# A change to a kernel

A Trainium2 kernel in raw Bass. Each change is traced through the code before it is run; then its result is given, and at the end why.

## The inputs

From the reference program:

~~~python
kernel_name = 'mk_perceiver_d1_seqx_r4_7192e1'
~~~

The reference program's inputs, by name, type and shape:

~~~text
x: float32 [8, 64, 256]
ctx_1024: float32 [8, 1601, 256]
L0_xattn_Wq: float32 [256, 256]
L0_xattn_bq: float32 [256]
L0_xattn_Wk: float32 [256, 256]
L0_xattn_bk: float32 [256]
L0_xattn_Wv: float32 [256, 256]
L0_xattn_bv: float32 [256]
L0_xattn_Wo: float32 [256, 256]
L0_xattn_bo: float32 [256]
L0_attn_Wq: float32 [256, 256]
L0_attn_bq: float32 [256]
L0_attn_Wk: float32 [256, 256]
L0_attn_bk: float32 [256]
L0_attn_Wv: float32 [256, 256]
L0_attn_bv: float32 [256]
L0_ffn_centroids: float32 [8, 256]
L0_ffn_routing_bias: float32 [8]
L0_ffn_Wfc_r: float32 [8, 1024, 256]
L0_ffn_Wproj_r: float32 [8, 256, 1024]
L0_ffn_Wfc_sh: float32 [2, 1024, 256]
L0_ffn_Wproj_sh: float32 [2, 256, 1024]
~~~

## The kernel

This version passes the check below. Parts that the changes do not touch are left out, as marked.

~~~python
from contextlib import ExitStack
import concourse.bass as bass
from concourse import mybir
ALU = mybir.AluOpType
ACT = mybir.ActivationFunctionType
AX_X = mybir.AxisListType.X
F32 = mybir.dt.float32
F32R = mybir.dt.float32r
U32 = mybir.dt.uint32
P = 128
D = 256
C = D // P
B, SQ, KV = 8, 64, 1601
T = B // 2
N = B * SQ
F = 1024
J = F // P
SHARED, ROUTED, TOP = 2, 8, 2
# ... lines 19 to 27 left out
OVER = (TOP * N - ROUTED) // P
SLOTS = ROUTED + OVER
DIRECT = 2
RING = 4
LEAD = 3
HALF = N // 2
UNITS = 2 * SHARED * J
# ... lines 35 to 40 left out
def plan():
# ... lines 42 to 55 left out
    order += [("T", t, 0), ("probT", late), ("T", t, 1), ("mixT", c), ("T", t, 2), ("z", late), ("T", t, 3),
# ... lines 57 to 59 left out
              ("W", t, 11, KT), ("lead", 1), ("split", 6), ("probT", c), ("lead", 2), ("split", 7), ("unit", 0),
              ("mixT", t), ("z", c), ("unit", 1),
              ("proj", t), ("norm3", c),
              ("unit", 2), ("norm2", t), ("split", 8), ("unit", 3), ("xn3T", c), ("xn2T", t),
              ("split", 9), ("unit", 4), ("tq", t), ("split", 10), ("unit", 5), ("sc", t), ("split", 11), ("unit", 6),
              ("exp2", t), ("v", t), ("unit", 7), ("split", 12), ("split", 13), ("probT", t), ("route", 0),
# ... lines 66 to 79 stand in the diff
        def sem(name):
            return whole.enter_context(nc.semaphore(name))
        ident = sb("ident", [P, P])
        mask = sb("mask", [P, P])
        neghalf = sb("neghalf", [P, T])
        tri = sb("tri", [P, P])
        ones = sb("ones", [P, P])
# ... lines 87 to 98 stand in the diff
        cq = sb("cq", [P, T])
        stats = sb("stats", [P, T, 6])
        mv = sb("mv", [P, T, 2])
        veps = sb("veps", [P, T])
        rstd = sb("rstd", [P, T])
# ... lines 104 to 116 left out
        idxf = sb("idxf", [P, T, TOP])
        hot = sb("hot", [P, TOP, T, ROUTED])
        gat = sb("gat", [P, TOP, T, ROUTED])
        chosen = sb("chosen", [P, T, ROUTED])
        before = sb("before", [P, T, ROUTED])
        total = sb("total", [P, ROUTED])
        rank = sb("rank", [P, T, ROUTED])
# ... lines 124 to 126 left out
        after = sb("after", [P, OVER, ROUTED])
        expert_f = sb("expert_f", [P, SLOTS])
        expert_of = sb("expert_of", [P, SLOTS], U32)
        base = sb("base", [P, 2, ROUTED])
        row = sb("row", [P, T, ROUTED])
        first = sb("first", [P, T, ROUTED])
        rows_of_f = sb("rows_of_f", [P, TOP, T])
        rows_of = sb("rows_of", [P, TOP, T], U32)
        g2 = sb("g2", [P, TOP, T])
        gap = sb("gap", [P, T])
# ... lines 137 to 144 stand in the diff
        with ExitStack() as phase1:
            sb("room_for_expert0", [P, J, STEP_W], F32, phase1)
            ctx, ctxT = [None, None], [None, None]
            for i in range(2):
                ctx[i] = sb(f"ctx{i}", [P, 2, KT, D], F32, phase1)
# ... lines 150 to 156 left out
            wrow = sb("wrow", [P, 2, D + 1], F32, phase1)
            product = sb("product", [P, D], F32, phase1)
            qT = sb("qT", [P, C, N], F32, phase1)
# ... lines 160 to 170 left out
        with ExitStack() as shared_phase:
            raw[0] = sb("raw0", [P, J, STEP_W], F32, shared_phase)
            whi[0] = sb("whi0", [P, J, STEP_W], F32R, shared_phase)
            wlo[0] = sb("wlo0", [P, J, STEP_W], F32R, shared_phase)
            raw[1] = sb("raw1", [P, J, STEP_W], F32, shared_phase)
            whi[1] = sb("whi1", [P, J, STEP_W], F32R, shared_phase)
            wlo[1] = sb("wlo1", [P, J, STEP_W], F32R, shared_phase)
        ring, dhi, dlo = [None] * RING, [None, None], [None, None]
# ... lines 179 to 185 stand in the diff
        ring[1] = sb("ring1", [P, J, STEP_W])
        picked = sb("picked", [P, TOP, T, D])
        y_rows = sb("y_rows", [P, SLOTS, D])
        sb("rest_of_wlo1", [P, (2 * J * STEP_W - TOP * N // P * D) // D - SLOTS, D])
        ring[2] = sb("ring2", [P, J, STEP_W])
        ring[3] = sb("ring3", [P, J, STEP_W])
        dhi[0] = sb("dhi0", [P, J, D], F32R)
        dlo[0] = sb("dlo0", [P, J, D], F32R)
        xrowT = sb("xrowT", [P, C, P])
        token_no = sb("token_no", [P, N])
# ... lines 196 to 201 stand in the diff
        PT = 4
        PO = 6
        CHAIN = 7
        def chain_bank(t):
            return CHAIN if t < T - 1 else PT + 1
        V_BANKS = (PT, PT, 3, PT + 1)
        LATE_BANKS = (PO, 3, CHAIN, PT + 1)
        x_in, query_squares_in, squares_in, cols_in, rows_in = (
            sem("x_in"), sem("query_squares_in"), sem("squares_in"), sem("cols_in"), sem("rows_in"))
        ctx_in = [sem("ctx0_in"), sem("ctx1_in")]
# ... lines 212 to 218 stand in the diff
        fold_ps, fold_act, fold_dve = sem("fold_ps"), sem("fold_act"), sem("fold_dve")
        var_ready, rstd_ready = sem("var_ready"), sem("rstd_ready")
        xn1_ready, xT_ps, xT_sb, q_ps, q_sb = (
            sem("xn1_ready"), sem("xT_ps"), sem("xT_sb"), sem("q_ps"), sem("q_sb"))
        scores_ps, nb_ready, exp_done = sem("scores_ps"), sem("nb_ready"), sem("exp_done")
        probT_ps, probT_act, probT_dve = sem("probT_ps"), sem("probT_act"), sem("probT_dve")
        pv_ps, mix_ready, mixT_ps, mixT_sb = sem("pv_ps"), sem("mix_ready"), sem("mixT_ps"), sem("mixT_sb")
        proj_ps, x1_ready, xn2_ready, xn2T_ps, xn2T_sb = (
            sem("proj_ps"), sem("x1_ready"), sem("xn2_ready"), sem("xn2T_ps"), sem("xn2T_sb"))
        tq_ps, tq_sb, c2_sb = sem("tq_ps"), sem("tq_sb"), sem("c2_sb")
        sc2_ps, sm_ready, nb2_ready, prob2_ready = (
            sem("sc2_ps"), sem("sm_ready"), sem("nb2_ready"), sem("prob2_ready"))
        v_ps, v_sb, prob2T_ps, prob2T_sb = sem("v_ps"), sem("v_sb"), sem("prob2T_ps"), sem("prob2T_sb")
        z_ps, x2_ready, xn3_ready, xn3T_ps, xn3T_sb = (
            sem("z_ps"), sem("x2_ready"), sem("xn3_ready"), sem("xn3T_ps"), sem("xn3T_sb"))
        xh_ready, xl_ready = sem("xh_ready"), sem("xl_ready")
        route_ps, rz_ready, sig_ready, gap_ready, tanh_done = (
# ... lines 236 to 243 stand in the diff
        down_ps = sem("down_ps")
        results_zeroed, places_ready, combined_ps = sem("results_zeroed"), sem("places_ready"), sem("combined_ps")
# ... lines 246 to 253 stand in the diff
        y_ready, y_out = sem("y_ready"), sem("y_out")
        H_BANKS = (0, 1, 4)
        SHARED_BANK = 2
        SLOT_OUT_BANKS, SLOT_X_BANK = (4, 6), 5
        ROUTE_BANK, RANK_BANK = 6, 7
        ORDER = plan()
        NORMS = {item: 2 + n for n, item in enumerate(item for item in ORDER if item[0] in ("proj", "z"))}
        def unit_at(n):
            return (n // J) % SHARED, n % J, n // (SHARED * J)
        block = whole.enter_context(nc.Block())
        @block.sync
        def _(sp):
            sp.dma_start(squares[:, 0:2], squares_d[:, 0:2]).then_inc(query_squares_in, 16)
            sp.dma_start(cols[:, :, :], cols_d.rearrange("(c p) n -> p c n", p=P)).then_inc(cols_in, 16)
            def load_ctxT(t):
                if t >= 2:
                    sp.wait_ge(scores_ps, SCH * (t - 1))
                for half, part in enumerate((ctxT_start_d, ctxT_rest_d)):
                    sp.dma_start(ctxT[t % 2][half][:, :, :, :], part[t]).then_inc(ctxT_in[t % 2][half], 16)
            def load_ctx(t):
                if t >= 2:
                    sp.wait_ge(pv_ps, t - 1)
                sp.dma_start(ctx[t % 2][:, :, 0:KT - 1, :], ctx_d[t]).then_inc(ctx_in[t % 2], 16)
                sp.dma_start(ctx[t % 2][0:KREM, :, KT - 1, :], ctx_rest_d[t]).then_inc(ctx_in[t % 2], 16)
            load_ctxT(0)
            sp.dma_start(squares[:, 2:7], squares_d[:, 2:7]).then_inc(squares_in, 16)
            load_ctx(0)
            sp.dma_start(rows[:, :], rows_d.partition_broadcast(P)).then_inc(rows_in, 16)
# ... lines 282 to 285 left out
            load_ctx(T - 1)
            sp.dma_start(raw[0][:, :, :], experts_d[0]).then_inc(raw_in[0], 16)
            sp.wait_ge(pv_ps, T - 1)
            sp.wait_ge(scores_ps, SCH * (T - 1))
# ... lines 290 to 299 stand in the diff
            sp.wait_ge(pv_ps, T)
            load(2, 2)
            load(3, 3)
            sp.wait_ge(wlo_ready, J)
            load(0, 0)
            sp.wait_ge(wlo_ready, 2 * J)
            load(1, 1)
            slots_x = slot_x_d.rearrange("(s p) d -> p s d", p=P)
            def load_rows(b, slot):
                sp.dma_start(xrow[:, b, :], slots_x[:, bass.ds(slot, 1), :].rearrange("p s d -> p (s d)")
                             ).then_inc(xrow_in[b], 16)
            sp.wait_ge(scattered, 16 * TOP * T)
# ... lines 312 to 323 stand in the diff
                load(b, expert)
            with sp.Fori(1, SLOTS // RING) as turn:
                for b in range(RING):
                    feed(b, turn * RING + b)
            for b in range(SLOTS % RING):
                feed(b, SLOTS - SLOTS % RING + b)
            sp.wait_ge(y_rows_out, 16 * (SLOTS - DIRECT))
            results = results_d[0:TOP * N].rearrange("(k t p) d -> p k t d", k=TOP, p=P)
            for k in range(TOP):
                sp.dma_start(picked[:, k, :, :], results[:, k, :, :]).then_inc(picked_in[k], 16)
            for half in range(2):
                sp.wait_ge(y_ready, half + 1)
                sp.dma_start(out_d[half * HALF:(half + 1) * HALF, :].rearrange("(t p) d -> p t d", p=P),
                             xs[:, 2 * half:2 * half + 2, :]).then_inc(y_out, 16)
            sp.wait_ge(y_out, 16 * 2)
        @block.gpsimd
        def _(pool):
            own = [0]
            def link(ins):
                own[0] += 1
                ins.then_inc(pool_own, 1)
                pool.wait_ge(pool_own, own[0])
            pool.memset(neghalf[:, :], -0.5).then_inc(consts, 1)
            link(pool.memset(ident[:, :], 0.0))
            pool.affine_select(out=ident[:, :], in_=ident[:, :], compare_op=ALU.not_equal, fill=1.0, base=0,
                               pattern=[[-1, P]], channel_multiplier=1).then_inc(consts, 1)
            pool.memset(ones[:, :], 1.0).then_inc(consts, 1)
            link(pool.memset(mask[:, :], 0.0))
            link(pool.affine_select(out=mask[:, :], in_=mask[:, :], compare_op=ALU.is_ge, fill=MASKED, base=0,
                                    pattern=[[-1, P]], channel_multiplier=1))
            pool.memset(mask[SQ:P, 0:SQ], MASKED).then_inc(consts, 1)
            pool.wait_ge(consts, 4)
# ... lines 356 to 362 stand in the diff
            link(pool.iota(over_no[:, :, :], pattern=[[1, OVER], [0, ROUTED]], base=0, channel_multiplier=0,
# ... lines 364 to 375 stand in the diff
                      allow_small_or_imprecise_dtypes=True).then_inc(consts, 1)
            pool.wait_ge(consts, 7)
            pool.wait_ge(var_ready, 1)
            pool.tensor_tensor(rstd[:, :], veps[:, :], neghalf[:, :], ALU.pow).then_inc(rstd_ready, 1)
            for what, *args in ORDER:
                if what in ("proj", "z"):
                    t, = args
                    pool.wait_ge(var_ready, NORMS[what, t])
                    pool.tensor_tensor(rstd[:, t:t + 1], veps[:, t:t + 1], neghalf[:, t:t + 1], ALU.pow
                                       ).then_inc(rstd_ready, 1)
# ... lines 386 to 420 stand in the diff
                return pe.matmul(out, lhsT, rhs, start=first, stop=last)
            def fold(b, left, right):
                for m in range(C):
                    for k in range(C):
# ... lines 425 to 446 left out
            pe.wait_ge(consts, 7)
            for t in range(T):
                pe.wait_ge(xn1_ready, t + 1)
                for c in range(C):
                    ins = pe.transpose(bank(PT + t // 2, (t % 2) * D + c * P, P),
                                       xn[:, t, c * P:(c + 1) * P], ident[:, :])
# ... lines 453 to 533 left out
            def chain_xn2T(t):
                pe.wait_ge(xn2_ready, t + 1)
                for c in range(C):
                    ins = pe.transpose(bank(chain_bank(t), c * P, P), xn[:, t, c * P:(c + 1) * P], ident[:, :])
# ... lines 538 to 569 left out
            def chain_xn3T(t):
                pe.wait_ge(xn3_ready, t + 1)
# ... lines 572 to 619 left out
            def unit_down(n):
# ... lines 621 to 631 left out
                ins.then_inc(down_ps, 1)
            def unit_hidden(n):
# ... lines 634 to 637 left out
                pe.wait_ge(wlo_ready, J * e + j + 1)
                hidden(n, slice(half * HALF, (half + 1) * HALF))
            def unit(n):
# ... lines 641 to 643 left out
            def slot_rows(b, n):
                pe.wait_ge(xrow_in[b], 16 * n)
                for c in range(C):
                    ins = pe.transpose(bank(SLOT_X_BANK, c * P, P), xrow[:, b, c * P:(c + 1) * P], ident[:, :])
                ins.then_inc(xrowT_ps, 1)
# ... lines 649 to 665 left out
            def slot_down(slot, b, half):
                if half == 0:
                    pe.wait_ge(y_rows_ready, slot + 1)
# ... lines 669 to 675 left out
                if half == 1:
                    ins.then_inc(slot_down_ps, 1)
# ... lines 678 to 687 left out
            def slot_step(slot, b, n, last=False):
                slot_hidden(b, 1)
                after, n_after = (b + 1) % RING, n + (b + 1) // RING
                if not last:
                    slot_rows(after, n_after)
                slot_down(slot, b, 0)
# ... lines 694 to 697 left out
                slot_down(slot, b, 1)
            pe.wait_ge(gelu_done, UNITS)
            slot_start(0, 0, 1)
            with pe.Fori(0, SLOTS // RING) as turn:
                for b in range(RING):
                    slot_step(turn * RING + b, b, turn + 1)
            for b in range(SLOTS % RING):
                slot = SLOTS - SLOTS % RING + b
                slot_step(slot, b, SLOTS // RING + 1, last=slot == SLOTS - 1)
            combine(DIRECT - 1)
        @block.scalar
        def _(act):
            act.dma_start(xs[:, :, :], x_d.rearrange("(t p) d -> p t d", p=P)).then_inc(x_in, 16)
# ... lines 711 to 768 left out
            def split(q):
                e, j = q // J, q % J
# ... lines 771 to 774 left out
                if q == J:
                    act.wait_ge(pv_ps, T)
                split_high(j, e % 2)
            def stage(n):
# ... lines 779 to 783 left out
                if n >= LEAD:
                    act.wait_ge(down_ps, n - LEAD + 1)
                act.activation(hhi[:, n % LEAD, :], hraw[:, n % LEAD, :], ACT.Copy).then_inc(hhi_ready, 1)
            def unit(n):
                if n + LEAD < UNITS:
# ... lines 789 to 794 left out
            def gates():
                act.wait_ge(gap_ready, 1)
                act.activation(gap[:, :], gap[:, :], ACT.Tanh, scale=0.5).then_inc(tanh_done, 1)
            def split_down(b, half):
                steps = slice(4 * half, 4 * half + 4)
                act.activation(dhi[b % 2][:, steps, :], ring[b][:, steps, C * P:STEP_W], ACT.Copy
                               ).then_inc(dhi_ready, 1)
            def first_split_down(half):
                act.wait_ge(ring_in[0], 16)
                split_down(0, half)
# ... lines 805 to 811 left out
            mine = {"T": probT_copy, "exp": exps, "xn2T": xn2T_copy, "tq": tq_copy, "exp2": exp2,
                    "probT": prob2T_copy, "xn3T": xn3T_copy, "split": split, "unit": unit,
                    "lead": stage, "sigmoid": route, "gates": gates,
                    "slot_down": first_split_down}
            for what, *args in ORDER:
                if what in mine:
                    mine[what](*args)
            def slot_features(slot, half):
                act.wait_ge(slot_hidden_ps, 2 * slot + half + 1)
                act.activation(slot_h[:, half, :], bank(H_BANKS[half]), ACT.Gelu).then_inc(slot_gelu, 1)
                act.wait_ge(slot_gelu, 2 * slot + half + 1)
                act.activation(slot_hhi[:, half, :], slot_h[:, half, :], ACT.Copy).then_inc(slot_hhi_ready, 1)
# ... lines 824 to 830 stand in the diff
                slot_features(slot, 1)
                if not last:
                    after, n_after = (b + 1) % RING, n + (b + 1) // RING
                    act.wait_ge(ring_in[after], 16 * n_after)
                    split_down(after, 0)
                    slot_features(slot + 1, 0)
                    split_down(after, 1)
            slot_features(0, 0)
            with act.Fori(0, SLOTS // RING) as turn:
                for b in range(RING):
                    slot_step(turn * RING + b, b, turn + 1)
            for b in range(SLOTS % RING):
                slot = SLOTS - SLOTS % RING + b
                slot_step(slot, b, SLOTS // RING + 1, last=slot == SLOTS - 1)
                if b >= SLOTS % RING - DIRECT:
                    last_high(slot - (SLOTS - DIRECT), b)
        @block.vector
        def _(dve):
            own = [0]
            def link(ins):
                own[0] += 1
                ins.then_inc(dve_own, 1)
                dve.wait_ge(dve_own, own[0])
            def stats_of(t):
                link(dve.bn_stats(stats[:, t, :], xs[:, t, :]))
                link(dve.bn_aggr(mv[:, t, :], stats[:, t, :]))
# ... lines 857 to 866 stand in the diff
            for t in range(T):
                ins = dve.bn_stats(stats[:, t, :], xs[:, t, :])
            link(ins)
            for t in range(T):
                ins = dve.bn_aggr(mv[:, t, :], stats[:, t, :])
            link(ins)
            dve.tensor_scalar(veps[:, :], mv[:, :, 1], EPS, None, ALU.add).then_inc(var_ready, 1)
            dve.wait_ge(consts, 7)
            dve.wait_ge(cols_in, 16)
            def spread(n, col):
                for c in range(C):
                    ins = dve.tensor_scalar(bcast[:, n, c, :], ones[:, :], cols[:, c, col:col + 1], None, ALU.mult)
                ins.then_inc(bcast_ready, 1)
# ... lines 880 to 886 stand in the diff
            dve.tensor_scalar(vecs[:, 0:C], bank(1, D + 1, C), SCALE, None, ALU.mult).then_inc(fold_dve, 1)
            dve.wait_ge(fold_dve, 1)
            for t in range(T):
                link(q_dot_bk(cq[:, t:t + 1], t, 0))
            spread(1, XBV)
            spread(2, ABK)
            def max_chunk(t, ch):
                dve.wait_ge(scores_ps, SCH * t + ch + 1)
                ins = dve.tensor_reduce(cmax[:, ch:ch + 1], psum[:, scols(ch)], AX_X, ALU.max)
                if ch == SCH - 1:
                    link(ins)
                    link(dve.tensor_reduce(small[:, 0:1], cmax[:, :], AX_X, ALU.max))
                    link(dve.tensor_tensor(small[:, 1:2], small[:, 0:1], cq[:, t:t + 1], ALU.add))
                    if t >= 1:
                        dve.wait_ge(exp_done, SCH * t)
                    dve.tensor_tensor(nb[:, :], cq[:, t:t + 1], small[:, 1:2], ALU.subtract).then_inc(nb_ready, 1)
# ... lines 903 to 906 left out
            dve.tensor_tensor(mix[:, :], bank(PO, 0, D), rows[:, 0:D], ALU.add).then_inc(fold_dve, 1)
            def bias_folds():
                dve.wait_ge(fold_ps, 6)
                dve.tensor_scalar(vecs[:, C:2 * C], bank(CHAIN, D + 1, C), SCALE, None, ALU.mult).then_inc(fold_dve, 1)
                dve.tensor_scalar(wrow[:, 1, :], bank(CHAIN, 0, D + 1), SCALE, None, ALU.mult).then_inc(fold_dve, 1)
                dve.wait_ge(fold_dve, 2)
                for t in range(T):
                    ins = dve.tensor_tensor(xs[:, t, :], xs[:, t, :], mix[:, :], ALU.add)
# ... lines 915 to 920 left out
            def mix_scale(t):
                dve.wait_ge(exp_done, SCH * (t + 1))
                link(dve.tensor_reduce(small[:, 2:3], lsum[:, t % 2, :], AX_X, ALU.add))
                link(dve.reciprocal(linv[:, 0:1], small[:, 2:3]))
                dve.wait_ge(pv_ps, t + 1)
                dve.tensor_scalar(mix[:, :], bank(PO, 0, D), linv[:, 0:1], None, ALU.mult).then_inc(mix_ready, 1)
# ... lines 927 to 930 left out
            def x1_add(t):
                dve.wait_ge(proj_ps, t + 1)
                dve.tensor_tensor(xs[:, t, :], bank(chain_bank(t), 0, D), xs[:, t, :], ALU.add).then_inc(x1_ready, 1)
# ... lines 934 to 939 left out
            def softmax2(t):
                dve.wait_ge(sc2_ps, t + 1)
                dve.wait_ge(c2_sb, t + 1)
                dve.tensor_tensor(sm[:, :], bank(chain_bank(t), 0, P), mask[:, :], ALU.add).then_inc(sm_ready, 1)
                dve.wait_ge(sm_ready, t + 1)
                link(dve.tensor_reduce(small2[:, 0:1], sm[:, :], AX_X, ALU.max))
                link(dve.tensor_tensor(small2[:, 1:2], small2[:, 0:1], c2[:, :], ALU.add))
                dve.tensor_tensor(nb2[:, :], c2[:, :], small2[:, 1:2], ALU.subtract).then_inc(nb2_ready, 1)
            def v_copy(t):
                dve.wait_ge(v_ps, t + 1)
                dve.tensor_tensor(v2[:, :], bank(V_BANKS[t], 0, D), rows[:, D:2 * D], ALU.add).then_inc(v_sb, 1)
            def x2_add(t):
# ... lines 952 to 954 left out
                dve.scalar_tensor_tensor(xs[:, t, :], bank(LATE_BANKS[t], 0, D), linv[:, 1:2], xs[:, t, :],
                                         ALU.mult, ALU.add).then_inc(x2_ready, 1)
                dve.wait_ge(x2_ready, t + 1)
                stats_of(t)
# ... lines 959 to 965 stand in the diff
                dve.tensor_tensor(xl[:, :, tok], xT[:, :, tok], xh[:, :, tok].bitcast(F32), ALU.subtract
                                  ).then_inc(xl_ready, 1)
            def x1_stats(t):
                x1_add(t)
# ... lines 970 to 974 left out
            def split_low(q, j, w):
                dve.wait_ge(whi_ready, q + 1)
                dve.tensor_tensor(wlo[w][:, j, :], raw[w][:, j, :], whi[w][:, j, :].bitcast(F32), ALU.subtract
                                  ).then_inc(wlo_ready, 1)
            def stage(n):
                dve.wait_ge(hhi_ready, n + 1)
                dve.tensor_tensor(hlo[:, n % LEAD, :], hraw[:, n % LEAD, :], hhi[:, n % LEAD, :].bitcast(F32),
                                  ALU.subtract).then_inc(hlo_ready, 1)
            def unit(n):
                if n + LEAD < UNITS:
                    stage(n + LEAD)
            def route():
# ... lines 987 to 989 left out
                dve.tensor_tensor(rz[:, 1, :, :], z,
                                  rows[:, 2 * D:2 * D + ROUTED].unsqueeze(1).to_broadcast([P, T, ROUTED]),
                                  ALU.add).then_inc(rz_ready, 1)
            def top2():
                dve.wait_ge(sig_ready, 1)
                sgf = sg[:, :, :, :].rearrange("p a t e -> p (a t e)")
                link(dve.tensor_scalar(sgf, sgf, 1.0, None, ALU.add))
# ... lines 997 to 1004 left out
            def mark():
                link(dve.tensor_copy(idxf[:, :, :], idx8[:, :, 0:TOP]))
                for k in range(TOP):
                    ins = dve.tensor_tensor(hot[:, k, :, :], iota8[:, :, :],
                                            idxf[:, :, k:k + 1].to_broadcast([P, T, ROUTED]), ALU.is_equal)
                link(ins)
            def choices():
                link(dve.tensor_tensor(chosen[:, :, :], hot[:, 0, :, :], hot[:, 1, :, :], ALU.add))
                for t in range(1, T):
                    link(dve.tensor_tensor(before[:, t, :], before[:, t - 1, :], chosen[:, t - 1, :], ALU.add))
                dve.tensor_tensor(total[:, :], before[:, T - 1, :], chosen[:, T - 1, :], ALU.add
                                  ).then_inc(chosen_ready, 1)
            def place():
                dve.wait_ge(rank_ps, 1)
                dve.tensor_copy(rank[:, :, :].rearrange("p t e -> p (t e)"), bank(RANK_BANK, 0, T * ROUTED))
                link(dve.tensor_copy(count[:, :], bank(RANK_BANK, T * ROUTED, ROUTED)))
                link(dve.tensor_scalar(over[:, 0, :], count[:, :], P + 0.5, None, ALU.is_gt))
                for most in (2 * P, 3 * P):
                    link(dve.scalar_tensor_tensor(over[:, 0, :], count[:, :], most + 0.5, over[:, 0, :],
                                                  ALU.is_gt, ALU.add))
            def place_experts():
                link(dve.tensor_tensor_scan(over[:, 1, :], ones8[:, :], over[:, 0, :], 0.0, ALU.mult, ALU.add))
                link(dve.tensor_tensor(over[:, 2, :], over[:, 1, :], over[:, 0, :], ALU.subtract))
                link(dve.tensor_scalar(base[:, 0, :], over[:, 2, :], ROUTED - 1.0, float(P), ALU.add, ALU.mult))
                link(dve.tensor_tensor(base[:, 1, :], iota128[:, :], base[:, 0, :], ALU.subtract))
            def place_rows():
                link(dve.tensor_scalar(first[:, :, :], rank[:, :, :], P - 0.5, None, ALU.is_lt))
                link(dve.tensor_tensor(first[:, :, :], first[:, :, :],
                                       base[:, 1, :].unsqueeze(1).to_broadcast([P, T, ROUTED]), ALU.mult))
                link(dve.tensor_tensor(row[:, :, :], rank[:, :, :],
                                       base[:, 0, :].unsqueeze(1).to_broadcast([P, T, ROUTED]), ALU.add))
                link(dve.tensor_tensor(row[:, :, :], row[:, :, :], first[:, :, :], ALU.add))
            def place_tokens():
                for k in range(TOP):
                    ins = dve.tensor_tensor(gat[:, k, :, :], hot[:, k, :, :], row[:, :, :], ALU.mult)
                link(ins)
                link(dve.tensor_reduce(rows_of_f[:, :, :], gat[:, :, :, :], AX_X, ALU.add))
                dve.tensor_copy(rows_of[:, :, :], rows_of_f[:, :, :]).then_inc(rows_of_ready, 1)
            def tables():
                link(dve.tensor_tensor(after[:, :, :], over[:, 1, :].unsqueeze(1).to_broadcast([P, OVER, ROUTED]),
                                       over_no[:, :, :], ALU.is_le))
                link(dve.tensor_reduce(expert_f[:, ROUTED:SLOTS], after[:, :, :], AX_X, ALU.add))
                link(dve.tensor_scalar(expert_f[:, ROUTED:SLOTS], expert_f[:, ROUTED:SLOTS], ROUTED - 1.0, None,
# ... lines 1048 to 1054 stand in the diff
                link(dve.tensor_reduce(g2[:, :, :], gat[:, :, :, :], AX_X, ALU.add))
# ... lines 1056 to 1068 stand in the diff
                dve.tensor_tensor(dlo[b % 2][:, steps, :], ring[b][:, steps, C * P:STEP_W],
                                  dhi[b % 2][:, steps, :].bitcast(F32), ALU.subtract).then_inc(dlo_ready, 1)
            mine = {"T": probT_copy, "bias_folds": bias_folds, "S": max_chunk, "W": weigh, "mixT": mixT_copy, "proj": x1_stats,
                    "norm2": norm2, "norm3": norm3,
                    "tq": c2_dot, "sc": softmax2, "v": v_copy, "z": x2_add, "xn3T": split_x,
                    "split": lambda q: split_low(q, q % J, q // J % 2),
                    "unit": unit, "lead": stage, "sigmoid": route, "top2": top2,
# ... lines 1076 to 1082 stand in the diff
            def low_features(slot, half):
                dve.wait_ge(slot_hhi_ready, 2 * slot + half + 1)
                dve.tensor_tensor(slot_hlo[:, half, :], slot_h[:, half, :], slot_hhi[:, half, :].bitcast(F32),
                                  ALU.subtract).then_inc(slot_hlo_ready, 1)
            def add_picked(k):
                dve.wait_ge(picked_in[k], 16)
                link(dve.tensor_tensor(xs[:, :, :], xs[:, :, :], picked[:, k, :, :], ALU.add))
# ... lines 1090 to 1102 stand in the diff
                    low_features(slot + 1, 0)
                else:
                    for k in range(TOP):
                        add_picked(k)
                if direct is not None:
# ... lines 1108 to 1114 stand in the diff
                                      ALU.mult).then_inc(y_rows_ready, 1)
                if not last:
                    split_down(slot + 1, (b + 1) % RING, 1)
            dve.memset(c2[:, :], 0.0).then_inc(y_rows_ready, 2)
            low_features(0, 0)
            with dve.Fori(0, SLOTS // RING) as turn:
                for b in range(RING):
                    slot_step(turn * RING + b, b)
            for b in range(SLOTS % RING):
                slot = SLOTS - SLOTS % RING + b
                slot_step(slot, b, slot - (SLOTS - DIRECT) if slot >= SLOTS - DIRECT else None)
            for half in range(2):
                dve.wait_ge(combined_ps, 2 * (DIRECT - 1) + half + 1)
                flat = xs[:, 2 * half:2 * half + 2, :].rearrange("p t d -> p (t d)")
                dve.tensor_tensor(flat, bank(SHARED_BANK + half), flat, ALU.add).then_inc(y_ready, 1)
def kernel(**inputs):
    import numpy as np
    import concourse.bacc as bacc
    from concourse import mybir as mb
    from concourse.bass_utils import run_bass_kernel_spmd
    a = {k: np.asarray(v) for k, v in inputs.items()}
    def up(w):
        return w.reshape(-1, J, P, C, P).transpose(0, 4, 1, 3, 2).reshape(-1, P, J, C * P)
    def down(w):
        return w.reshape(-1, D, J, P).transpose(0, 3, 2, 1)
# ... lines 1140 to 1143 left out
    squares = np.concatenate([squares, beside[:, :, None]], axis=2)
# ... lines 1145 to 1147 left out
    arrays = {
        "x_in_dram": a["x"].reshape(N, D),
# ... lines 1150 to 1158 left out
        "experts_dram": np.concatenate([
            np.concatenate([up(a["L0_ffn_Wfc_sh"]), down(a["L0_ffn_Wproj_sh"])], axis=3),
            np.concatenate([up(a["L0_ffn_Wfc_r"]), down(a["L0_ffn_Wproj_r"])], axis=3)]),
    }
    arrays = {k: np.ascontiguousarray(v) for k, v in arrays.items()}
# ... lines 1164 to 1172 stand in the diff
~~~

## The check

Each version is built for the chip and then run in the instruction-level simulator with its race detector on. The run must end, and the outputs must be finite and agree with the reference within bounds. A version can fail by a data race, a semaphore race, a deadlock, NaN or inf, wrong values, a read of memory that it has not written, or a refusal by the build. The simulator fills memory that was never written with NaN and refuses most reads of bytes that still belong to an earlier tile. The race detector takes semaphore waits and drains, with what follows from them, as order. Queue order serves between TensorE's matmuls and transposes, except in the row-tile case below; on another engine it does not order a compute instruction's write after an earlier compute instruction's read, whatever the distance. It also counts as data races, when nothing orders them, two engines on one PSUM bank and 32-partition quadrant, reads included; two matmuls from different row tiles of one tiling mode into one bank and quadrant; and two Pool instructions in which different Q7 cores both read or both write the same 16 partitions, the cores being counted from each operand's start partition. A wait on an engine's compute instruction covers its earlier compute instructions. Most reads of SBUF or PSUM bytes last written under another tensor's name are refused, padding included.

## Change 1, to the kernel above

~~~diff
--- before.py
+++ after.py
@@ -66,14 +66,14 @@
               ("unit", 8), ("split", 14), ("z", t), ("route", 1), ("unit", 9), ("norm3", t), ("split", 15),
               ("route", 2), ("unit", 10), ("xn3T", t), ("unit", 11), ("route", 3), ("sigmoid", ),
               ("top2", ), ("indices", ),
-              ("unit", 12), ("hot", ), ("choices", ), ("unit", 13), ("unit", 14), ("unit", 15), ("rank", ),
+              ("unit", 12), ("hot", ), ("choices", ), ("gap", ), ("unit", 13), ("unit", 14), ("unit", 15), ("gates", ), ("rank", ),
               ("place", ), ("place_experts", ), ("unit", 16), ("place_rows", ), ("place_tokens", ),
-              ("unit", 17), ("tables", ), ("unit", 18), ("gap", ), ("unit", 19), ("gates", ), ("unit", 20),
+              ("unit", 17), ("tables", ), ("unit", 18), ("unit", 19), ("unit", 20),
               ("unit", 21), ("unit", 22), ("unit", 23)]
     order += [("unit", 24), ("slot_down", 0), ("unit", 25), ("unit", 26), ("slot_down", 1), ("unit", 27),
               ("unit", 28), ("unit", 29), ("unit", 30), ("unit", 31), ("slot_rows", )]
     return order
-def build(nc, x_d, ctx_d, ctx_rest_d, ctxT_start_d, ctxT_rest_d, squares_d, cols_d, rows_d, experts_d, out_d, slot_x_d, notes_d, results_d):
+def build(nc, x_d, ctx_d, ctx_rest_d, ctxT_start_d, ctxT_rest_d, squares_d, cols_d, rows_d, experts_d, out_d, slot_x_d, results_d):
     with ExitStack() as whole:
         def sb(name, shape, dt=F32, stack=whole):
             return stack.enter_context(nc.sbuf_tensor(name, shape, dt))
@@ -87,12 +87,12 @@
         iota8 = sb("iota8", [P, T, ROUTED])
         iota128 = sb("iota128", [P, ROUTED])
         over_no = sb("over_no", [P, OVER, ROUTED])
-        zeros = sb("zeros", [P, D])
+        empty_row = sb("empty_row", [P, D + 2])
         cols = sb("cols", [P, C, NCOLS])
         rows = sb("rows", [P, 2 * D + ROUTED])
         vecs = sb("vecs", [P, 2 * C])
         xs = sb("xs", [P, T, D])
-        xn = sb("xn", [P, T, D])
+        xn = sb("xn", [P, T, D + 2])
         xT = sb("xT", [P, C, N])
         xh = sb("xh", [P, C, N], F32R)
         xl = sb("xl", [P, C, N], F32R)
@@ -137,8 +137,6 @@
         hraw = sb("hraw", [P, LEAD, HALF])
         hhi = sb("hhi", [P, LEAD, HALF], F32R)
         hlo = sb("hlo", [P, LEAD, HALF], F32R)
-        notes = sb("notes", [P, TOP, T, 2])
-        blank_notes = sb("blank_notes", [P, SLOTS, 2])
         slot_notes = sb("slot_notes", [P, SLOTS, 2])
         result_row = sb("result_row", [P, SLOTS], U32)
         token_of = sb("token_of", [P, 2, DIRECT])
@@ -179,7 +177,7 @@
         ring[0] = sb("ring0", [P, J, STEP_W])
         dhi[1] = sb("dhi1", [P, J, D], F32R)
         dlo[1] = sb("dlo1", [P, J, D], F32R)
-        xrow = sb("xrow", [P, RING, D])
+        xrow = sb("xrow", [P, RING, D + 2])
         slot_h = sb("slot_h", [P, 2, BANK])
         slot_hhi = sb("slot_hhi", [P, 2, BANK], F32R)
         slot_hlo = sb("slot_hlo", [P, 2, BANK], F32R)
@@ -196,6 +194,7 @@
         places = sb("places", [P, DIRECT, N], F32R)
         last_hi = sb("last_hi", [P, DIRECT, D], F32R)
         last_lo = sb("last_lo", [P, DIRECT, D], F32R)
+        second = sb("second", [P, T, D + 2])
         psum = whole.enter_context(nc.psum_tensor("psum", [P, 8 * BANK], F32))
         def bank(b, lo=0, n=BANK):
             return psum[:, b * BANK + lo:b * BANK + lo + n]
@@ -212,7 +211,7 @@
         ctxT_in = [[sem("ctxT0_start_in"), sem("ctxT0_rest_in")], [sem("ctxT1_start_in"), sem("ctxT1_rest_in")]]
         raw_in = [sem("raw0_in"), sem("raw1_in")]
         ring_in = [sem(f"ring{b}_in") for b in range(RING)]
-        xrow_in, notes_in = [sem(f"xrow{b}_in") for b in range(RING)], sem("notes_in")
+        xrow_in = [sem(f"xrow{b}_in") for b in range(RING)]
         consts = sem("consts")
         pool_own, dve_own = sem("pool_own"), sem("dve_own")
         bcast_ready, warm_ready = sem("bcast_ready"), sem("warm_ready")
@@ -236,8 +235,8 @@
             sem("route_ps"), sem("rz_ready"), sem("sig_ready"), sem("gap_ready"), sem("tanh_done"))
         chosen_ready, rank_ps, expert_ready, rows_of_ready = (
             sem("chosen_ready"), sem("rank_ps"), sem("expert_ready"), sem("rows_of_ready"))
-        slots_zeroed, notes_blank, scattered, notes_ready, noted = (
-            sem("slots_zeroed"), sem("notes_blank"), sem("scattered"), sem("notes_ready"), sem("noted"))
+        slots_zeroed, scattered, second_ready, notes_ready, noted = (
+            sem("slots_zeroed"), sem("scattered"), sem("second_ready"), sem("notes_ready"), sem("noted"))
         whi_ready, wlo_ready = sem("whi_ready"), sem("wlo_ready")
         hidden_ps, gelu_done, hhi_ready, hlo_ready = (
             sem("hidden_ps"), sem("gelu_done"), sem("hhi_ready"), sem("hlo_ready"))
@@ -246,8 +245,8 @@
         last_hi_ready, last_lo_ready = sem("last_hi_ready"), sem("last_lo_ready")
         xrowT_ps, xrowT_sb, slot_hidden_ps, slot_gelu = (
             sem("xrowT_ps"), sem("xrowT_sb"), sem("slot_hidden_ps"), sem("slot_gelu"))
-        slot_down_ps, result_row_ready, y_rows_ready, y_rows_out = (
-            sem("slot_down_ps"), sem("result_row_ready"), sem("y_rows_ready"), sem("y_rows_out"))
+        slot_down_ps, y_rows_ready, y_rows_out = (
+            sem("slot_down_ps"), sem("y_rows_ready"), sem("y_rows_out"))
         slot_hhi_ready, slot_hlo_ready, dhi_ready, dlo_ready = (
             sem("slot_hhi_ready"), sem("slot_hlo_ready"), sem("dhi_ready"), sem("dlo_ready"))
         picked_in = [sem(f"picked{k}_in") for k in range(TOP)]
@@ -290,10 +289,9 @@
             sp.dma_start(raw[1][:, :, :], experts_d[1]).then_inc(raw_in[1], 16)
             sp.wait_ge(consts, 7)
             sp.dma_start(slot_x_d.rearrange("(s p) d -> p s d", p=P),
-                         zeros[:, :].unsqueeze(1).to_broadcast([P, SLOTS, D])).then_inc(slots_zeroed, 16)
-            sp.dma_start(notes_d.rearrange("(s p) n -> p s n", p=P), blank_notes[:, :, :]).then_inc(notes_blank, 16)
+                         empty_row[:, :].unsqueeze(1).to_broadcast([P, SLOTS, D + 2])).then_inc(slots_zeroed, 16)
             sp.dma_start(results_d[0:TOP * N].rearrange("(s p) d -> p s d", p=P),
-                         zeros[:, :].unsqueeze(1).to_broadcast([P, TOP * T, D])).then_inc(results_zeroed, 16)
+                         empty_row[:, 0:D].unsqueeze(1).to_broadcast([P, TOP * T, D])).then_inc(results_zeroed, 16)
             def load(b, expert):
                 sp.dma_start(ring[b][:, :, :], experts_d[bass.ds(expert + SHARED, 1)].rearrange("e p j w -> p (e j) w")
                              ).then_inc(ring_in[b], 16)
@@ -312,12 +310,10 @@
             sp.wait_ge(down_ps, UNITS - J)
             for b in range(RING):
                 load_rows(b, b)
-            sp.wait_ge(noted, 16 * TOP * T)
-            sp.dma_start(slot_notes[:, :, :], notes_d.rearrange("(s p) n -> p s n", p=P)).then_inc(notes_in, 16)
             sp.wait_ge(expert_ready, 1)
             def feed(b, slot):
                 expert = sp.value_load(expert_of[0:1, bass.ds(slot, 1)], min_val=0, max_val=ROUTED - 1)
-                sp.wait_ge(xrowT_ps, slot - RING + 1)
+                sp.wait_ge(noted, slot - RING + 1)
                 load_rows(b, slot)
                 sp.wait_ge(slot_hidden_ps, 2 * (slot - RING) + 2)
                 sp.wait_ge(dlo_ready, 2 * (slot - RING) + 2)
@@ -356,7 +352,9 @@
             link(pool.memset(tri[:, :], 1.0))
             pool.affine_select(out=tri[:, :], in_=tri[:, :], compare_op=ALU.is_ge, fill=0.0, base=-1,
                                pattern=[[1, P]], channel_multiplier=-1).then_inc(consts, 1)
-            pool.memset(zeros[:, :], 0.0).then_inc(consts, 1)
+            link(pool.memset(empty_row[:, :], 0.0))
+            pool.iota(empty_row[:, D:D + 1], pattern=[[0, 1]], base=TOP * N, channel_multiplier=1,
+                      allow_small_or_imprecise_dtypes=True).then_inc(consts, 1)
             pool.wait_ge(consts, 6)
             link(pool.iota(iota128[:, :], pattern=[[P, ROUTED]], base=0, channel_multiplier=0,
                            allow_small_or_imprecise_dtypes=True))
@@ -364,12 +362,8 @@
                            allow_small_or_imprecise_dtypes=True))
             link(pool.iota(expert_f[:, :], pattern=[[1, SLOTS]], base=0, channel_multiplier=0,
                            allow_small_or_imprecise_dtypes=True))
-            link(pool.memset(blank_notes[:, :, :], 0.0))
-            link(pool.iota(blank_notes[:, :, 0], pattern=[[P, SLOTS]], base=TOP * N, channel_multiplier=1,
+            link(pool.iota(xn[:, :, D], pattern=[[P, T]], base=0, channel_multiplier=1,
                            allow_small_or_imprecise_dtypes=True))
-            for k in range(TOP):
-                link(pool.iota(notes[:, k, :, 0], pattern=[[P, T]], base=k * N, channel_multiplier=1,
-                               allow_small_or_imprecise_dtypes=True))
             link(pool.memset(before[:, 0, :], 0.0))
             link(pool.memset(ones8[:, :], 1.0))
             pool.iota(iota8[:, :, :], pattern=[[0, T], [1, ROUTED]], base=0, channel_multiplier=0,
@@ -386,35 +380,39 @@
             pool.wait_ge(probT_ps, TG * T)
             link(pool.iota(token_no[:, :], pattern=[[1, N]], base=0, channel_multiplier=0,
                            allow_small_or_imprecise_dtypes=True))
+            pool.iota(second[:, :, D], pattern=[[P, T]], base=N, channel_multiplier=1,
+                      allow_small_or_imprecise_dtypes=True).then_inc(second_ready, 1)
+            for t in range(T):
+                pool.wait_ge(xn3_ready, t + 1)
+                pool.tensor_copy(second[:, t, 0:D], xn[:, t, 0:D]).then_inc(second_ready, 1)
             pool.wait_ge(slots_zeroed, 16)
             pool.wait_ge(rows_of_ready, 1)
-            for k in range(TOP):
+            pool.wait_ge(notes_ready, 1)
+            pool.wait_ge(second_ready, T + 1)
+            for k, rows_k in enumerate((xn, second)):
                 for t in range(T):
                     pool.indirect_dma_start(out=slot_x_d,
                                             out_offset=bass.IndirectOffsetOnAxis(ap=rows_of[:, k, t:t + 1], axis=0),
-                                            in_=xn[:, t, :], in_offset=None).then_inc(scattered, 16)
-            pool.wait_ge(notes_blank, 16)
-            pool.wait_ge(notes_ready, 1)
-            for k in range(TOP):
-                for t in range(T):
-                    pool.indirect_dma_start(out=notes_d,
-                                            out_offset=bass.IndirectOffsetOnAxis(ap=rows_of[:, k, t:t + 1], axis=0),
-                                            in_=notes[:, k, t, :], in_offset=None).then_inc(noted, 16)
-            pool.wait_ge(notes_in, 16)
-            pool.tensor_copy(result_row[:, :], slot_notes[:, :, 0]).then_inc(result_row_ready, 1)
-            pool.wait_ge(result_row_ready, 1)
-            ids = slot_notes[:, SLOTS - DIRECT:SLOTS, 0]
-            link(pool.tensor_scalar(token_of[:, 0, :], ids, N - 0.5, float(N), ALU.is_gt, ALU.mult))
-            link(pool.tensor_tensor(token_of[:, 1, :], ids, token_of[:, 0, :], ALU.subtract))
-            for n in range(DIRECT):
+                                            in_=rows_k[:, t, :], in_offset=None).then_inc(scattered, 16)
+            def place_last(n):
+                slot = SLOTS - DIRECT + n
+                pool.wait_ge(noted, slot + 1)
+                number = slot_notes[:, slot, 0:1]
+                link(pool.tensor_scalar(token_of[:, 0, n:n + 1], number, N - 0.5, float(N), ALU.is_gt, ALU.mult))
+                link(pool.tensor_tensor(token_of[:, 1, n:n + 1], number, token_of[:, 0, n:n + 1], ALU.subtract))
                 pool.tensor_scalar(places[:, n, :], token_no[:, :], token_of[:, 1, n:n + 1], None, ALU.is_equal
                                    ).then_inc(places_ready, 1)
             pool.wait_ge(results_zeroed, 16)
             for slot in range(SLOTS - DIRECT):
+                if slot == SLOTS - DIRECT - 1:
+                    place_last(0)
+                pool.wait_ge(noted, slot + 1)
+                link(pool.tensor_copy(result_row[:, slot:slot + 1], slot_notes[:, slot, 0:1]))
                 pool.wait_ge(y_rows_ready, slot + 3)
                 pool.indirect_dma_start(out=results_d,
                                         out_offset=bass.IndirectOffsetOnAxis(ap=result_row[:, slot:slot + 1], axis=0),
                                         in_=y_rows[:, slot, :], in_offset=None).then_inc(y_rows_out, 16)
+            place_last(1)
         @block.tensor
         def _(pe):
             def mm(out, lhsT, rhs, first, last):
@@ -824,7 +822,7 @@
             def last_high(n, b):
                 slot = SLOTS - DIRECT + n
                 act.wait_ge(slot_down_ps, slot + 1)
-                act.wait_ge(notes_in, 16)
+                act.wait_ge(noted, slot + 1)
                 act.activation(last_hi[:, n, :], bank(SLOT_OUT_BANKS[b % 2], 0, D), ACT.Copy,
                                scale=slot_notes[:, slot, 1:2]).then_inc(last_hi_ready, 1)
             def slot_step(slot, b, n, last=False):
@@ -857,10 +855,10 @@
                 dve.tensor_scalar(veps[:, t:t + 1], mv[:, t, 1:2], EPS, None, ALU.add).then_inc(var_ready, 1)
             def norm(t, ready):
                 dve.wait_ge(rstd_ready, ready)
-                return dve.tensor_scalar(xn[:, t, :], xs[:, t, :], mv[:, t, 0:1], rstd[:, t:t + 1],
+                return dve.tensor_scalar(xn[:, t, 0:D], xs[:, t, :], mv[:, t, 0:1], rstd[:, t:t + 1],
                                          ALU.subtract, ALU.mult)
             def q_dot_bk(out, t, attention):
-                return dve.tensor_tensor_reduce(product[:, :], xn[:, t, :], wrow[:, attention, 0:D], 1.0,
+                return dve.tensor_tensor_reduce(product[:, :], xn[:, t, 0:D], wrow[:, attention, 0:D], 1.0,
                                                 wrow[:, attention, D:D + 1], ALU.mult, ALU.add, out)
             dve.memset(sm[:, :], 0.0).then_inc(warm_ready, 1)
             dve.wait_ge(x_in, 16)
@@ -880,7 +878,7 @@
             spread(0, XBK)
             dve.wait_ge(rstd_ready, 1)
             for t in range(T):
-                dve.tensor_scalar(xn[:, t, :], xs[:, t, :], mv[:, t, 0:1], rstd[:, t:t + 1],
+                dve.tensor_scalar(xn[:, t, 0:D], xs[:, t, :], mv[:, t, 0:1], rstd[:, t:t + 1],
                                   ALU.subtract, ALU.mult).then_inc(xn1_ready, 1)
             dve.wait_ge(fold_ps, 2)
             dve.tensor_scalar(wrow[:, 0, :], bank(1, 0, D + 1), SCALE, None, ALU.mult)
@@ -959,7 +957,7 @@
             def norm3(t):
                 norm(t, NORMS["z", t]).then_inc(xn3_ready, 1)
                 dve.wait_ge(xn3_ready, t + 1)
-                link(dve.tensor_tensor(xs[:, t, :], xs[:, t, :], xn[:, t, :], ALU.add))
+                link(dve.tensor_tensor(xs[:, t, :], xs[:, t, :], xn[:, t, 0:D], ALU.add))
             def split_x(t):
                 tok = slice(t * P, (t + 1) * P)
                 dve.wait_ge(xh_ready, t + 1)
@@ -1048,7 +1046,6 @@
                                        ALU.min))
                 dve.tensor_copy(expert_of[:, :], expert_f[:, :]).then_inc(expert_ready, 1)
             def gap_of():
-                dve.wait_ge(rows_of_ready, 1)
                 for k in range(TOP):
                     ins = dve.tensor_tensor(gat[:, k, :, :], hot[:, k, :, :], sg[:, 0, :, :], ALU.mult)
                 link(ins)
@@ -1056,13 +1053,15 @@
                 dve.tensor_tensor(gap[:, :], g2[:, 0, :], g2[:, 1, :], ALU.subtract).then_inc(gap_ready, 1)
             def gates():
                 dve.wait_ge(tanh_done, 1)
-                for k in range(TOP):
-                    ins = dve.tensor_scalar(notes[:, k, :, 1], gap[:, :], 0.5 - k, 0.5, ALU.mult, ALU.add)
+                for k, rows_k in enumerate((xn, second)):
+                    ins = dve.tensor_scalar(rows_k[:, :, D + 1], gap[:, :], 0.5 - k, 0.5, ALU.mult, ALU.add)
                 ins.then_inc(notes_ready, 1)
-            def rows_copy(n):
-                dve.wait_ge(xrowT_ps, n)
+            def rows_copy(slot, b):
+                dve.wait_ge(xrowT_ps, slot + 1)
                 dve.tensor_copy(xrowT[:, :, :].rearrange("p c n -> p (c n)"), bank(SLOT_X_BANK, 0, D)
                                 ).then_inc(xrowT_sb, 1)
+                dve.tensor_copy(slot_notes[:, bass.ds(slot, 1), :].rearrange("p s n -> p (s n)"), xrow[:, b, D:D + 2]
+                                ).then_inc(noted, 1)
             def split_down(slot, b, half):
                 steps = slice(4 * half, 4 * half + 4)
                 dve.wait_ge(dhi_ready, 2 * slot + half + 1)
@@ -1076,7 +1075,7 @@
                     "indices": indices, "hot": mark, "choices": choices, "place": place,
                     "place_experts": place_experts, "place_rows": place_rows, "place_tokens": place_tokens,
                     "tables": tables, "gap": gap_of, "gates": gates,
-                    "slot_rows": lambda: rows_copy(1), "slot_down": lambda half: split_down(0, 0, half)}
+                    "slot_rows": lambda: rows_copy(0, 0), "slot_down": lambda half: split_down(0, 0, half)}
             for what, *args in ORDER:
                 if what in mine:
                     mine[what](*args)
@@ -1090,13 +1089,14 @@
             def last_low(n, b):
                 slot = SLOTS - DIRECT + n
                 dve.wait_ge(last_hi_ready, n + 1)
+                dve.wait_ge(noted, slot + 1)
                 dve.scalar_tensor_tensor(last_lo[:, n, :], bank(SLOT_OUT_BANKS[b % 2], 0, D), slot_notes[:, slot, 1:2],
                                          last_hi[:, n, :].bitcast(F32), ALU.mult, ALU.subtract
                                          ).then_inc(last_lo_ready, 1)
             def slot_step(slot, b, direct=None):
                 last = direct == DIRECT - 1
                 if not last:
-                    rows_copy(slot + 2)
+                    rows_copy(slot + 1, (b + 1) % RING)
                 low_features(slot, 1)
                 if not last:
                     split_down(slot + 1, (b + 1) % RING, 0)
@@ -1108,7 +1108,7 @@
                     last_low(direct, b)
                 else:
                     dve.wait_ge(slot_down_ps, slot + 1)
-                    dve.wait_ge(notes_in, 16)
+                    dve.wait_ge(noted, slot + 1)
                     dve.tensor_scalar(y_rows[:, bass.ds(slot, 1), :].rearrange("p s d -> p (s d)"),
                                       bank(SLOT_OUT_BANKS[b % 2], 0, D),
                                       slot_notes[:, bass.ds(slot, 1), 1:2].rearrange("p s n -> p (s n)"), None,
@@ -1164,9 +1164,8 @@
     nc = bacc.Bacc("TRN2", target_bir_lowering=False, num_devices=1)
     args = [nc.dram_tensor(k, v.shape, mb.dt.from_np(v.dtype), kind="ExternalInput").ap() for k, v in arrays.items()]
     out = nc.dram_tensor("out_dram", (N, D), mb.dt.float32, kind="ExternalOutput").ap()
-    slot_x = nc.dram_tensor("slot_x_dram", (SLOTS * P, D), mb.dt.float32, kind="Internal").ap()
-    notes = nc.dram_tensor("notes_dram", (SLOTS * P, 2), mb.dt.float32, kind="Internal").ap()
+    slot_x = nc.dram_tensor("slot_x_dram", (SLOTS * P, D + 2), mb.dt.float32, kind="Internal").ap()
     results = nc.dram_tensor("results_dram", (TOP * N + SLOTS * P, D), mb.dt.float32, kind="Internal").ap()
-    build(nc, *args, out, slot_x, notes, results)
+    build(nc, *args, out, slot_x, results)
     r = run_bass_kernel_spmd(nc, [arrays], core_ids=[0])
     return r.results[0]["out_dram"].reshape(B, SQ, D)
~~~

### Trace

1. The hunks, in order.
 - `plan`: `("gap", )` moves to before unit 13 and `("gates", )` to after unit 15.
 - Signature: `notes_d` is dropped.
 - SBUF: `zeros` becomes `empty_row` [P, 258]. `xn` becomes [P, 4, 258]. `notes` and `blank_notes` go. `xrow` becomes [P, 4, 258]. `second` [P, 4, 258] is added after the rings.
 - Semaphores: `notes_in`, `notes_blank` and `result_row_ready` go; `second_ready` is new; `noted` is reused.
 - SP: zeroing reads `empty_row`; `feed` waits on `noted`.
 - Pool: new iotas, copies into `second`, scatters of 258-wide rows, and `place_last` with per-slot `result_row`.
 - ACT and DVE: `xn` is sliced to 0:D; `rows_copy` also fills `slot_notes`; waits on `noted` replace those on `notes_in`.
 - Host: `slot_x` is D + 2 wide.

2. Constants. N = 512, J = 8, OVER = 1016 // 128 = 7, SLOTS = 15, so `Fori` on PE, ACT and DVE makes three turns and three slots remain. `consts`: neghalf, ident, ones and mask give 4, tri 5, the `empty_row` iota 6, the `iota8` iota 7. The memset of `empty_row` is linked before its iota, and SP waits for 7 before reading it. The count closes.

3. The moved gap. Could `gat` be overwritten while still read? `gap_of` ends with `link(dve.tensor_reduce(g2...` , so that read finishes before `place_tokens` writes `gat`. `mark` ends in `link(ins)`, so `hot` and earlier DVE writes are complete. ACT `gates` waits on `gap_ready`, produced before unit 13 on DVE; DVE `gates` waits on `tanh_done` after unit 15. Both engines follow ORDER, so no cycle forms here.

4. Scatter sources. `xn[:, :, D]` comes from a linked Pool iota, D+1 from DVE `gates`, and 0:D from `norm3`. `second` gets D from an iota, 0:D from four copies after `xn3_ready`, and D+1 from DVE. `second_ready` reaches 1 + 4 = 5 = T + 1, which Pool waits for along with `notes_ready`. The Pool and DVE writes to `second` touch different columns. All 258 columns are written and ordered before the DMAs.

5. `noted`. `rows_copy(slot, b)` waits for `xrowT_ps` at slot + 1, which follows PE's wait on `xrow_in`, so the row has landed. It raises `noted` to slot + 1. `feed(0, 4)` waits for 1, `feed(2, 14)` for 11; each means that the DVE read and the PE transpose of that ring entry are done. Slot 13's step copies slot 14, so `place_last(1)` gets its 15. Pool's `y_rows_ready` wait of slot + 3 matches the initial increment of 2. No deadlock is visible; the body of `combine` is left out.

6. Dump rows. The old iota gave each slot its own rows, `pattern=[[P, SLOTS]]`. Now every empty row p in any slot carries 1024 + p. The 13 scattered slots hold 1664 rows against at most 1024 real ones, so several slots must name the same dump row. `pool.indirect_dma_start(out=results_d, ...)` for slot s is followed by slot s+1's with no wait on `y_rows_out`, and the Trainium skill (DMA page) says that two DMAs are not ordered by their queue. These are unordered DRAM writes to the same rows. Their gate is 0, they write zeros, and nobody reads the rows, so values survive; if the detector resolves actual rows it is a race.

7. Sizes in the overlay. `xrow` grows from 4 * 256 * 4 = 4096 B to 4128 B per partition. Is that room free? `ring[..., C * P:STEP_W]` feeds D-wide `dhi`, so STEP_W = 512 and each of raw0, whi0, wlo0, raw1, whi1, wlo1 takes 8 * 512 * 4 = 16384 B. After `shared_phase` closes, the next tensors take the same addresses from the same base:
 - `ring0`: 16384 B over raw0.
 - `dhi1` + `dlo1`: 8192 + 8192 B over whi0.
 - `xrow`, `slot_h`, `slot_hhi`, `slot_hlo`: formerly 4 * 4096 = 16384 B over wlo0, an exact fit.
 - `ring1`: over raw1.
 - `picked` 8192, `y_rows` 15360, `rest_of_wlo1` 9 * 1024 = 9216: 32768 B, over whi1 and wlo1.

 The filler named `rest_of_wlo1` confirms the intended alignment. Now the third group takes 16416 B. `ring1` starts 32 B into raw1 and ends 32 B into whi1, on every partition, unless the allocator pads further, which enlarges the shift.

8. Does anything still use those 32 B of whi1? They are `whi1[:, 0, 0:8]`. `up` puts the weights of chunk j at `[:, j, c*P + f]`, so these are up-projection weights for j = 0 of shared expert 1. `unit_at(8)` = (1, 0, 0) and `unit_at(24)` = (1, 0, 1): both units need them.

9. When are they overwritten? SP does `sp.wait_ge(wlo_ready, 2 * J)` then `load(1, 1)`. `wlo_ready` reaches 16 after split 15, between units 9 and 10. That wait protects raw1, whose last reader is the split. It does not cover whi1, which is still live through unit 31. Unit 8's hidden matmuls are already behind, since DVE's `stage` needs later `hhi_ready` values. Unit 24's hidden matmuls, issued three units ahead at about unit 21, are not: PE waits only on `wlo_ready` at J * 1 + 0 + 1 = 9 for the weights. No printed wait orders this reader against the `ring1` write; `ring_in[1]` is waited for by ACT in `slot_step`, after all units.

10. Consequence. The DMA writes the last 8 floats of `ring1[:, 7, :]` over `whi1[:, 0, 0:8]`, and PE reads `whi1` with nothing ordering the two. It is therefore a race on any schedule. If the load lands first, as its many units of lead suggest, the bytes were last written under `ring1`, so the same read could instead be refused; the values would also be wrong. The shifted tail of `slot_hlo` falls on raw1, dead by then, and is harmless.

11. Remaining places. Later shifts: `picked` and `y_rows` move within whi1 and wlo1, written only after the units. `ring2` and `ring3` start 32 B past the end of wlo1, still clear of it. `place_last` links each `token_of` column before use; an empty row gives 512 + p, matching no token. Net growth outside the overlay is about 4 KiB, and the total cannot be formed.

12. Weighing. The shift of `ring1` into live `whi1` is certain and is met in the shared units, well before the dump-row writes of step 6. It shows as an unordered DMA write and TensorE read of the same SBUF bytes; the refusal of a foreign tensor's bytes at that same read is the close alternative. The forecast is failure, by a data race first.

Verdict before the run: it fails with a data race (chance of passing: 7 in 100).

### Result

The version read memory that it had not written, or went out of bounds.

~~~text
RuntimeError: Attempt to read data for sbuf tensor whi1 (id: 96) accessed memory that's potentially conflicting with
  - ring1 (line 79, 
~~~

## Trying a fix

Steps 7 to 10 found this fault. The message names `whi1` (id 96) as read and `ring1` as the conflicting tensor; line 79 belongs to `ring1`, and the rest is cut. The 32 B growth of `xrow` must leave the overlay, whose group needs exactly 16384 B.

~~~diff
--- before.py
+++ after.py
@@ -178,5 +178,5 @@
         dhi[1] = sb("dhi1", [P, J, D], F32R)
         dlo[1] = sb("dlo1", [P, J, D], F32R)
-        xrow = sb("xrow", [P, RING, D + 2])
+        places = sb("places", [P, DIRECT, N], F32R)
         slot_h = sb("slot_h", [P, 2, BANK])
         slot_hhi = sb("slot_hhi", [P, 2, BANK], F32R)
@@ -192,5 +192,5 @@
         xrowT = sb("xrowT", [P, C, P])
         token_no = sb("token_no", [P, N])
-        places = sb("places", [P, DIRECT, N], F32R)
+        xrow = sb("xrow", [P, RING, D + 2])
         last_hi = sb("last_hi", [P, DIRECT, D], F32R)
         last_lo = sb("last_lo", [P, DIRECT, D], F32R)
~~~

`places` takes 2 * 512 * 4 = 4096 B, so `ring1` starts on `raw1` again and ends before `whi1`. Pool writes `places` after `noted` 14, long after the last use of `wlo0`. `xrow` is loaded after `down_ps` 24, likely past every phase-one reader. Space does not grow, and `second` keeps its address. What stays open is `second` over left-out phase-one tensors and the shared dump rows of step 6. Chance of passing: 77 in 100.

The patched version failed with a data race.

~~~text
RaceCondition: Single-core race (core 0)
WRITE(results_dram) without proper synchronization with prior op WRITE(results_dram) that updates y_rows_out to 32, but this WRITE only waited on y_rows_out >= 0. Both are SDMA packets (numbered per (queue, engine) ring, over the whole run, in the order their producers registered them): prior is packet #9 on SWDGE queue 0 (qPoolDynamic) engine 8; current is packet #12 on SWDGE queue 0 (qPoolDynamic) engine 8: same ring (engine 8), but no packet from #9 up to (not including) #12 carries DMB or WB, and a bit on the later packet itself orders nothing before it. Remedy: DMB or WB on the earlier pa [cut]
[cut]
~~~

### A second try, on top of the first

The read of `whi1` is no longer refused; the race that step 6 described now shows. Both writes go to `results_dram` from Pool's queue, packets 9 and 12 of engine 8. The earlier DMA raises `y_rows_out` to 32, so it is that of slot 1; the later one waited only for 0. The remedy is cut. Every empty row p of `empty_row` carries TOP * N + p = 1024 + p, so empty rows at p in two slots name one dump row. The old `blank_notes` iota stepped by P per slot and kept them apart. A ring does not order a write after an earlier write, so a completion wait has to. A wait for 16 * slot before each result DMA supplies it for every pair and keeps the one shared `empty_row`.

~~~diff
--- before.py
+++ after.py
@@ -410,4 +410,6 @@
                 link(pool.tensor_copy(result_row[:, slot:slot + 1], slot_notes[:, slot, 0:1]))
                 pool.wait_ge(y_rows_ready, slot + 3)
+                if slot > 0:
+                    pool.wait_ge(y_rows_out, 16 * slot)
                 pool.indirect_dma_start(out=results_d,
                                         out_offset=bass.IndirectOffsetOnAxis(ap=result_row[:, slot:slot + 1], axis=0),
~~~

Before slot s, exactly s result DMAs have been issued, so 16 * s means that all of them have landed, and each later write is ordered after them. Their increments depend on nothing that comes later, so no cycle arises, and SP still waits for 16 * 13. Nothing grows in memory. What remains is a fault in the left-out lines or in where `second` lies, which the earlier reports may have hidden. Chance of passing: 86 in 100.

The patched version passed the check.

The run confirms both patches together in the simulator; the patched version was not run on a chip. Together they cure both faults and give up the overlap between result scatters. "must leave the overlay" and "a completion wait has to" say too much: `load(1, 1)` could wait for the last hidden matmul on `whi1`, and an offset of P per slot could keep dump rows apart. That phase one is done before `xrow` is loaded rests partly on left-out lines.

## Why change 1 failed

For the overlay, the check's rule decides: most reads of SBUF or PSUM bytes last written under another tensor's name are refused, and the matmul's read of `whi1` is one of them. `wlo_ready` shows that `raw1` has been read, not that `whi1` is finished with. Before the change, the exact fit kept `ring1` on `raw1` alone. By the code, a chip could be harmed too: no printed wait keeps the DMA from overwriting up-projection weights that are still needed.

For the dump rows, the rule is that within one ring a write after an earlier write is not ordered, and nothing is ordered across engines. The Trainium skill (DMA page) names the completion semaphore as the order an author has. Before the change, distinct dump rows made it unnecessary. By the code, the values would survive on a chip: the empty rows carry gate 0 and nobody reads the dump rows.

The trace in hindsight. Steps 7 to 9 reached the first cause; their sizes, `unit_at` values and split position recount correctly. The error lies in step 12, in choosing which report comes first. Step 10 held the right answer, that "the same read could instead be refused", and step 12 called the refusal the close alternative but put "a data race first" without giving a reason.

The printed order favoured the refusal. The load is released by split 15, before unit 10, while unit 24's hidden matmul is issued about eleven units later by step 9's own estimate. That the pair was also unordered does not make the race the first message.

Step 6's second fault was real for the check as well. It left open whether the detector resolves actual rows; with the overlay mended, the next run reported that race, and the patched version passed once each scatter waited for the ones before it. Step 3 is loose in saying that `gap_of` ends with the linked reduction: the subtraction into `gap` comes after it, but the link still covers the read of `gat`, so its conclusion holds.

To carry over. When a tensor inside a hand-aligned SBUF overlay grows, add up the group in bytes and see which live tensor the next one then covers. If that tensor's next read comes after the overwrite, this checker can refuse the read, as it did here, even where the pair is also unordered. Harmless values do not excuse a race in this check: scatters that may name the same dump row need to be ordered, for example by a completion wait, or given distinct rows.
